# A change to a kernel

A Trainium2 kernel in raw Bass. Each change is traced through the code before it is run; then its result is given, and at the end why.

## The inputs

The reference program's inputs, by name, type and shape:

~~~text
L0_attn_x: float32 [4, 2048, 256]
L0_attn_Wqkv: float32 [768, 256]
L0_attn_bqkv: float32 [768]
L0_attn_Wpre: float32 [16, 16]
L0_attn_Wpost: float32 [16, 16]
L0_attn_Wout: float32 [256, 256]
L0_attn_bout: float32 [256]
L0_ffn_ln_gamma: float32 [256]
L0_ffn_ln_beta: float32 [256]
L0_ffn_mu: float32 [256, 16, 16]
L0_ffn_scale: float32 [1]
L0_ffn_w1: float32 [16, 256, 64]
L0_ffn_b1: float32 [16, 64]
L0_ffn_w2: float32 [16, 64, 256]
L0_ffn_b2: float32 [16, 256]
~~~

## The kernel

This version passes the check below. Parts that the changes do not touch are left out, as marked.

~~~python
from contextlib import ExitStack
import math
import concourse.bass as bass
from concourse import mybir
import numpy as np
F32 = mybir.dt.float32
F32R = mybir.dt.float32r
F16 = mybir.dt.float16
I32 = mybir.dt.int32
ALU = mybir.AluOpType
ACT = mybir.ActivationFunctionType
X = mybir.AxisListType.X
P = 128
B, N, DIM = 4, 2048, 256
H, HD = 16, 16
HALF = HD // 2
KT = DIM // P
QI = P // H
HQ = QI // 2
HP = P // 2
TI = 16
NIT = N // (TI * QI)
TG = 8
GI = TG * QI
JT = N // P
NC = 4
CW = N // NC
NP = NC // 2
KQ = 2 * KT
JC = JT // NC
JH = JT // 2
LC = 3
NL = LC * CW
N2 = N // 2
GQ = H // 4
E, S, HID = 16, 16, 64
ES = E * S
EP = E // 2
PSCALE = 1024.0
LIFT = 14
RLIFT = 24
MDROP = PSCALE * 2.0 ** -RLIFT
ASCALE, KSCALE = 256.0, 16.0
SSCALE = 1.0 / (ASCALE * KSCALE)
LN_EPS = 1e-5
NORM_EPS2 = 1e-24
MAGIC = 1597463007.0
LOW = -3.0e38
NEWTON = 3
FIRST = dict(bias=1, y=4, residual=10, root1=(11, 4))
LATER = dict(norm=2, root2=(3, 4), turn_u=5, logits=6, keep=10, weigh=10, combine=10, turn_c=11)
LATER_END = dict(norm=2, root2=(3, 2), turn_u=6, logits=7, keep=8, weigh=8, combine=8, turn_c=9)
WHOLE = dict(bias=1, y=4, residual=5, root1=(6, 2), norm=11, root2=(12, 2), turn_u=13, logits=14, keep=15,
             weigh=15, combine=15, turn_c=15)
def in_work(it):
    if it == NIT:
        return []
    if it == NIT - 1:
        return [(it - 2, LATER_END), (it - 1, WHOLE)]
    return [(r, at) for r, at in ((it - 2, LATER), (it - 1, FIRST)) if r >= 0]
def seq_layer(nc, x, xT, wqk, wv, bqk, bv, wpre, wpost, imask, wout, bout, gamma, beta, mu, scale,
              w1, b1, w2, b2, cos_t, sin_t, ident_d, out):
    ctx = ExitStack()
    with ctx:
        def sb(name, shape, dt=F32):
            return ctx.enter_context(nc.sbuf_tensor(name, shape, dt))
        def sem(name):
            return ctx.enter_context(nc.semaphore(name))
        d_x1 = nc.dram_tensor("d_x1", (B, NIT, P, DIM), F32).ap()
        d_xn = nc.dram_tensor("d_xn", (B, NIT, P, DIM), F32).ap()
        d_lg = nc.dram_tensor("d_lg", (B, NIT, P, ES), F32).ap()
        d_ct = nc.dram_tensor("d_ct", (B, NIT, P, KT, P), F32).ap()
        big = sb("big", [P, JT * H * GI])
        PT = big[:, :].bitcast(F16).rearrange("p (j g s i) -> p j g s i", j=JT, g=H, s=2)
        KH = sb("KH", [P, KQ, NP, CW], F16)
        KL = sb("KL", [P, KQ, NP, CW], F16)
        V = sb("V", [P, JT, H, 2, HD], F16)
        Q = sb("Q", [P, KT, N])
        AX = sb("AX", [P, TG, KQ, 2, P], F16)
        at = sb("at", [P, KT, P])
        pr = sb("pr", [P, 2, N])
        ph = sb("ph", [P, 2, N], F16)
        pl = sb("pl", [P, 2, N], F16)
        rh = sb("rh", [P, 4, 2, HP], F16)
        rl = sb("rl", [P, 4, 2, HP], F16)
        rt = sb("rt", [P, HP])
        wpre_s = sb("wpre_s", [P, H])
        wpre_q = sb("wpre_q", [P, H])
        wpost_s = sb("wpost_s", [P, H])
        imask_s = sb("imask_s", [P, QI])
        bqk_s = sb("bqk_s", [P, 6])
        bv_s = sb("bv_s", [P, DIM])
        wout_s = sb("wout_s", [P, GQ, DIM])
        bout_s = sb("bout_s", [P, DIM])
        gamma_s = sb("gamma_s", [P, DIM])
        beta_s = sb("beta_s", [P, DIM])
        scale_s = sb("scale_s", [P, 1])
        mu_s = sb("mu_s", [P, KT, ES])
        ident = sb("ident", [P, P])
        ones = sb("ones", [P, P])
        top = sb("top", [P, 2, 2])
        nb = sb("nb", [P, 2, 2])
        sums = sb("sums", [P, 2, 2])
        nm = sb("nm", [P, 2])
        ff = sb("ff", [P, 2, 2])
        ws = sb("ws", [P, 2, 2])
        rc = sb("rc", [P, 2])
        tot = sb("tot", [P, 2])
        rr = sb("rr", [P, 2, 2])
        rp = sb("rp", [P, 2, HP])
        ot = sb("ot", [P, GQ, P])
        xr = sb("xr", [P, DIM])
        xb = sb("xb", [P, DIM])
        t1 = sb("t1", [P, DIM])
        x1 = sb("x1", [P, DIM])
        xn = sb("xn", [P, DIM])
        t2 = sb("t2", [P, DIM])
        xuT = sb("xuT", [P, KT, P])
        lg = sb("lg", [P, ES])
# ... lines 120 to 138 left out
        def part(n):
            nonlocal o
            v = big[:, o:o + n]
            o += n
            return v
# ... lines 144 to 155 left out
        XN = part(JT * (DIM + 1)).rearrange("p (r d) -> p r d", r=JT)
        LG = pr[:, :, :].rearrange("p a n -> p (a n)").rearrange("p (r e) -> p r e", r=JT)
        CT = part(JT * ES).rearrange("p (r e) -> p r e", r=JT)
        MB = part(ES)
# ... lines 160 to 162 left out
        SO = part(KT * DIM).rearrange("p (k d) -> p k d", k=KT)
        HB = part(EP * S).rearrange("p (a s) -> p a s", a=EP)
# ... lines 165 to 172 left out
        psS = ctx.enter_context(nc.psum_tensor("psS", [P, NC, CW], F32))
        psP = ctx.enter_context(nc.psum_tensor("psP", [P, 2, CW], F32))
        psO = ctx.enter_context(nc.psum_tensor("psO", [P, CW], F32))
        psM = ctx.enter_context(nc.psum_tensor("psM", [P, CW], F32))
# ... lines 177 to 179 left out
        s_gone = sem("s_gone")
        s_w = sem("s_w")
        s_xT = [sem("s_xT0"), sem("s_xT1")]
        s_k = sem("s_k")
        s_q = sem("s_q")
        s_raw = sem("s_raw")
        s_v = sem("s_v")
        s_vc = sem("s_vc")
        s_vh = sem("s_vh")
        s_vl = sem("s_vl")
        s_rk = sem("s_rk")
        s_kh = sem("s_kh")
        s_rq = sem("s_rq")
        s_er = sem("s_er")
        s_kp = sem("s_kp")
        s_A = sem("s_A")
        s_ax = [sem(f"s_ax{k}") for k in range(TG)]
        s_S = sem("s_S")
        s_mx = sem("s_mx")
        s_exp = sem("s_exp")
        s_nb = sem("s_nb")
        s_nm = sem("s_nm")
        s_ws = sem("s_ws")
        s_f = sem("s_f")
        s_tot = sem("s_tot")
        s_rec = sem("s_rec")
        s_r0 = sem("s_r0")
        s_rh = sem("s_rh")
        s_rp = sem("s_rp")
        s_rl = sem("s_rl")
        s_ph = sem("s_ph")
        s_pl = sem("s_pl")
        s_plg = sem("s_plg")
        s_D = sem("s_D")
        s_mh = sem("s_mh")
        s_ml = sem("s_ml")
        s_F = sem("s_F")
        s_oc = sem("s_oc")
        s_xr = sem("s_xr")
        s_xb = sem("s_xb")
        s_y = sem("s_y")
        s_dv = sem("s_dv")
        s_nw = sem("s_nw")
# ... lines 223 to 225 left out
        s_x1 = sem("s_x1")
        s_xn = sem("s_xn")
        s_xuT = sem("s_xuT")
        s_xuTc = sem("s_xuTc")
        s_L = sem("s_L")
        s_Lc = sem("s_Lc")
        s_nrm = sem("s_nrm")
        s_E = sem("s_E")
        s_C = sem("s_C")
        s_CT = sem("s_CT")
        s_CTc = sem("s_CTc")
        s_st = sem("s_st")
        s_ld = sem("s_ld")
        s_ldc = sem("s_ldc")
        s_mp = sem("s_mp")
        s_md = sem("s_md")
        s_ma = sem("s_ma")
        s_out = sem("s_out")
        FROM_ONE = [s_A, s_nb, s_nm, s_ws, s_f, s_tot, s_rec, s_r0, s_rp, s_rh, s_rl, s_pl, s_plg, s_D, s_F, s_y, s_mx, s_exp, s_ph,
                    s_mh, s_ml, s_oc, s_CTc, s_t1, s_xb, s_st, s_nw, s_out, s_er]
        block = ctx.enter_context(nc.Block())
        wpost_2 = wpost.rearrange("(p two) g -> p two g", two=2)[:, 0, :]
        imask_2 = imask.rearrange("(p two) i -> p two i", two=2)[:, 0, :]
        CONSTS = [(wpre_s[:, :], wpre), (wpost_s[0:HP, :], wpost_2), (wpost_s[HP:P, :], wpost_2),
                  (imask_s[0:HP, :], imask_2), (imask_s[HP:P, :], imask_2), (bqk_s[:, 0:4], bqk),
                  (bqk_s[0:HP, 4:6], bqk[HP:P, 2:4]), (bqk_s[HP:P, 4:6], bqk[0:HP, 2:4]),
                  (bv_s[:, :], bv), (wout_s[:, :, :], wout), (bout_s[:, :], bout),
                  (gamma_s[:, :], gamma), (beta_s[:, :], beta), (scale_s[:, :], scale),
                  (mu_s[:, :, :], mu), (ident[:, :], ident_d)]
        def apart(e):
            e.sem_inc(s_carry, 1)
        def barrier(e, k):
            e.drain().then_inc(s_gone, 1)
            e.wait_ge(s_gone, 5 * k)
            apart(e)
        LEAD = TG - 1
        NW_DMA = 8 * 16
        NW = 8 * NEWTON + 1
        MP_MAXT, MP_MB, MP_SLOTS = 1, 2, 3
        MP_SIT, MP_H, MP_SO = 4, 5, 6
        MP = 6 + JT
        MD_CM, MD_DG = 1, 2
        MD_MB = 3
        MD_SUB = 4
        MD_REC, MD_SI, MD_SIT, MD_HB, MD_HZ, MD_SO = 9, 10, 11, 12, 13, 14
        MD_ROW = MD_SO
        MD_OUT = MD_ROW + 2 * JT + 1 + 3 + 4 * NEWTON
        MD = MD_OUT + 4
        MA = 6
        @block.sync
        def _(sp):
            for dst, src in CONSTS:
                sp.dma_start(dst, src).then_inc(s_const, 16)
            def tables():
                sp.dma_start(wqk_s, wqk).then_inc(s_w, 16)
                sp.dma_start(wv_s, wv).then_inc(s_w, 16)
                sp.dma_start(cos_s, cos_t).then_inc(s_w, 16)
                sp.dma_start(sin_s, sin_t).then_inc(s_w, 16)
                for half in range(2):
                    rows = slice(half * HP, (half + 1) * HP)
                    for dst, src in ((cosk, cos_t), (sink, sin_t)):
                        by_pair = src[rows, :].rearrange("p (c two n) -> p c two n", c=NP, two=2)
                        sp.dma_start(dst[rows, :, :], by_pair[:, :, half, :]).then_inc(s_w, 16)
            def keys_load(b, c):
                sp.dma_start(xT_s[c % 2], xT[b][:, :, c * CW:(c + 1) * CW]).then_inc(s_xT[c % 2], 16)
# ... lines 291 to 294 left out
            for b in range(B):
# ... lines 296 to 299 left out
                def row_load(r):
                    R = b * NIT + r
                    sp.wait_ge(s_xb, R + 1)
                    sp.dma_start(xr[:, :], x[b][r]).then_inc(s_xr, 16)
                def store_normed(r):
                    R = b * NIT + r
                    sp.wait_ge(s_x1, R + 1)
                    sp.dma_start(d_x1[b][r], x1[:, :]).then_inc(s_st, 16)
                    sp.wait_ge(s_xn, R + 1)
                    sp.dma_start(d_xn[b][r], xn[:, :]).then_inc(s_st, 16)
                def store_routed(r):
                    R = b * NIT + r
                    sp.wait_ge(s_Lc, R + 1)
                    sp.dma_start(d_lg[b][r], lg[:, :]).then_inc(s_st, 16)
                    sp.wait_ge(s_CTc, R + 1 + 1)
                    sp.dma_start(d_ct[b][r], cT[:, :, :]).then_inc(s_st, 16)
                def exchange(it, t):
                    T = (b * NIT + it) * TI + t
                    k8 = t % TG
                    sp.wait_ge(s_A, T * 4 + 4 + 1)
                    for half in range(2):
                        mine, other = slice(half * HP, (half + 1) * HP), slice((1 - half) * HP, (2 - half) * HP)
                        sp.dma_start(AX[mine, k8, KT:KQ, :, :], AX[other, k8, 0:KT, :, :]).then_inc(s_ax[k8], 16)
# ... lines 323 to 338 left out
                last = NIT - 1
                sp.wait_ge(s_A, tiles * 4 + 1)
                sp.dma_start(w1_s, w1).then_inc(s_ld, 16)
                sp.dma_start(w2_s, w2).then_inc(s_ld, 16)
                sp.wait_ge(s_st, (b + 1) * (64 * NIT) - 64 + 1)
                sp.wait_ge(s_pl, tiles * 2 + 1)
                sp.wait_ge(s_plg, tiles + 1)
                sp.dma_start(LG[:, 0:last, :], d_lg[b][0:last].rearrange("r p e -> p r e")).then_inc(s_ld, 16)
                sp.wait_ge(s_F, (b + 1) * (2 * NIT * NC) + NC)
                sp.dma_start(XN[:, 0:last, 0:DIM], d_xn[b][0:last].rearrange("r p d -> p r d")).then_inc(s_ld, 16)
                sp.dma_start(b1_s, b1).then_inc(s_ld, 16)
# ... lines 350 to 352 left out
                R = b * NIT + last
# ... lines 354 to 373 left out
        def _(g):
            for s_ in FROM_ONE:
                g.sem_inc(s_, 1)
            g.sem_inc(s_F, NC - 1)
            g.memset(ones[:, :], 1.0).then_inc(s_setup, 1)
            barrier(g, 1)
            with g.Fori(0, B) as b:
                for c in range(NC):
# ... lines 382 to 395 left out
                    g.wait_ge(s_rq, base + 5)
                    g.tensor_tensor(Q[:, 1, n], tc, td, ALU.add).then_inc(s_rq, 1)
                g.wait_ge(s_rq, b * (6 * NC) + 6 * NC)
                g.wait_ge(s_kp, (b + 1) * (4 * NC))
                apart(g)
                def mixq(it, t, fresh):
                    T = (b * NIT + it) * TI + t
                    if not fresh:
                        g.wait_ge(s_S, T * 2 - (TG - 1) * 2)
                    g.wait_ge(s_A, T * 4 + 1)
                    for h in range(2):
                        i0 = it * (TI * QI) + (t * QI + h * HQ)
                        v = at[:, :, h * HP:(h + 1) * HP].rearrange("p k (g i) -> p k g i", g=H)
                        apart(g)
                        g.tensor_tensor(v, Q[:, :, bass.ds(i0, HQ)].unsqueeze(2).broadcast_to([P, KT, H, HQ]),
                                        wpre_q[:, :].unsqueeze(1).unsqueeze(3).broadcast_to([P, KT, H, HQ]),
                                        ALU.mult).then_inc(s_A, 1)
                def mixq_high(it, t):
                    T = (b * NIT + it) * TI + t
                    g.wait_ge(s_A, T * 4 + 2 + 1)
                    apart(g)
                    g.tensor_copy(AX[:, t % TG, 0:KT, 0, :], at[:, :, :]).then_inc(s_A, 1)
                def mixq_low(it, t):
                    T = (b * NIT + it) * TI + t
                    g.wait_ge(s_A, T * 4 + 3 + 1)
                    g.tensor_tensor(AX[:, t % TG, 0:KT, 1, :], at[:, :, :], AX[:, t % TG, 0:KT, 0, :],
                                    ALU.subtract).then_inc(s_A, 1)
                def add_bias(r):
                    R = b * NIT + r
                    g.wait_ge(s_xr, R * 16 + 16)
                    g.wait_ge(s_t1, R + 1)
                    g.tensor_tensor(xb[:, :], xr[:, :], bout_s[:, :], ALU.add).then_inc(s_xb, 1)
                def newton(r, n0, n1, v, y, z, last):
                    R = b * NIT + r
                    for n in range(n0, n1):
# ... lines 431 to 438 left out
                        elif m == 2:
                            apart(g)
                            g.tensor_scalar(z, z, -0.5, 1.5, ALU.mult, ALU.add).then_inc(s_nw, 1)
                        else:
                            g.tensor_tensor(y, y, z, ALU.mult).then_inc(s_nw, 1)
                def root1(r, n0, n1):
                    if n0 == 0 < n1:
                        g.wait_ge(s_seed, b * NIT + r + 1)
                    newton(r, n0, n1, vr[:, :], yr[:, :], zr[:, :], -1)
                def root2(r, n0, n1):
                    if n0 == 0 < n1:
                        g.wait_ge(s_sq, b * NIT + r + 1)
                    newton(r, 4 * NEWTON + n0, 4 * NEWTON + n1, vq[:, :], yq[:, :], zq[:, :], NW - 1)
# ... lines 452 to 466 left out
                def low(T, t, early):
                    g.wait_ge(s_ph, T * 2 + 2 + 1)
                    if not early:
                        g.wait_ge(s_D, (T - 1) * 2 + 1)
                    g.tensor_tensor(pl[:, t % 2, NL:N], pr[:, t % 2, NL:N], ph[:, t % 2, NL:N],
                                    ALU.subtract).then_inc(s_plg, 1)
                def lower_bound(T, t):
                    p = t % 2
                    g.wait_ge(s_nb, T * 2 + 2 + 1)
                    apart(g)
                    g.tensor_scalar(nm[:, p:p + 1], nb[:, p, 0:1], nb[:, p, 1:2], None, ALU.min).then_inc(s_nm, 1)
                def total(T, t):
                    p = t % 2
                    g.wait_ge(s_exp, T * 2 + 2 + 1)
                    g.wait_ge(s_f, T + 1 + 1)
                    g.tensor_tensor(ws[:, p, :], sums[:, p, :], ff[:, p, :], ALU.mult).then_inc(s_ws, 1)
                    g.wait_ge(s_ws, T + 1 + 1)
                    g.tensor_tensor(tot[:, p:p + 1], ws[:, p, 0:1], ws[:, p, 1:2], ALU.add).then_inc(s_tot, 1)
                def weights(T, t):
                    p = t % 2
                    g.wait_ge(s_rec, T + 1 + 1)
                    g.tensor_tensor(rr[:, p, :], ff[:, p, :], rc[:, p:p + 1].broadcast_to([P, 2]), ALU.mult)\
                     .then_inc(s_r0, 1)
                def post(T, t):
                    g.wait_ge(s_r0, T + 1 + 1)
                    g.wait_ge(s_rl, T + 1)
                    apart(g)
                    g.tensor_tensor(rp[:, :, :], rt[:, :].unsqueeze(1).broadcast_to([P, 2, HP]),
                                    rr[:, t % 2, :].unsqueeze(2).broadcast_to([P, 2, HP]), ALU.mult).then_inc(s_rp, 1)
                def post_high(T, t, early):
                    g.wait_ge(s_rp, T + 1 + 1)
                    if not early:
                        g.wait_ge(s_D, (T - 3) * 2 + 1)
                    apart(g)
                    g.tensor_copy(rh[:, t % 4, :, :], rp[:, :, :]).then_inc(s_rh, 1)
                def post_low(T, t):
                    g.wait_ge(s_rh, T + 1 + 1)
                    g.tensor_tensor(rl[:, t % 4, :, :], rp[:, :, :], rh[:, t % 4, :, :],
                                    ALU.subtract).then_inc(s_rl, 1)
                def slot(it, t, first, live=True):
                    T = (b * NIT + it) * TI + t
# ... lines 508 to 531 left out
                    for r, at in in_work(it):
                        if t == at.get("bias"):
                            add_bias(r)
                    roots(it, t, 3)
# ... lines 536 to 548 left out
        def _(a):
            barrier(a, 1)
            with a.Fori(0, B) as b:
                for c in range(NC):
                    if c >= 2:
                        a.wait_ge(s_rq, b * (6 * NC) + 6 * (c - 1))
                    for f in range(2):
                        a.wait_ge(s_q, b * (2 * NC) + 2 * c + f + 1)
                        a.activation(raw[c % 2][:, f, :], psS[:, f, :], ACT.Identity,
                                     bias=bqk_s[:, f:f + 1]).then_inc(s_raw, 1)
                    if c == 0:
                        a.wait_ge(s_out, b * 64 + 1)
                    for h in range(2):
                        n_v = b * (2 * NC) + 2 * c + h
                        a.wait_ge(s_vc, n_v + 1)
                        a.activation(V[:, JC * c + 2 * h:JC * c + 2 * h + 2, :, 0, :], vb[h], ACT.Copy).then_inc(s_vh, 1)
                    for k, kr in enumerate((kr0, kr1)):
                        a.wait_ge(s_rk, b * (4 * NC) + 4 * c + 1 + k)
                        a.activation(KH[:, c % 2 * KT + k, c // 2, :], kr, ACT.Copy,
                                     scale=KSCALE).then_inc(s_kh, 1)
                def bound(T, t, h):
                    p = t % 2
                    a.wait_ge(s_mx, T * 2 + h + 1 + 1)
                    a.activation(nb[:, p, h:h + 1], top[:, p, h:h + 1], ACT.Copy, bias=LIFT * math.log(2.0),
                                 scale=-SSCALE).then_inc(s_nb, 1)
                def exps(T, t, h, early):
                    p = t % 2
                    a.wait_ge(s_nb, T * 2 + h + 1 + 1)
                    if not early:
                        a.wait_ge(s_pl, (T - 2) * 2 + h + 1 + 1)
                        if h == 0:
                            a.wait_ge(s_tot, T - 2 + 1 + 1)
                        else:
                            a.wait_ge(s_plg, T - 2 + 1 + 1)
                    a.activation(pr[:, p, h * N2:(h + 1) * N2], psS[:, 2 * h:2 * h + 2, :].rearrange("p c n -> p (c n)"),
                                 ACT.Exp, bias=nb[:, p, h:h + 1], scale=SSCALE,
                                 accum_out=sums[:, p, h:h + 1]).then_inc(s_exp, 1)
                def factor(T, t, early):
                    p = t % 2
                    a.wait_ge(s_nm, T + 1 + 1)
                    if not early:
                        a.wait_ge(s_r0, T - 2 + 1 + 1)
                    a.activation(ff[:, p, :], nb[:, p, :], ACT.Exp, bias=nm[:, p:p + 1], scale=-1.0).then_inc(s_f, 1)
                def mixed_high(T, t, c, Gd):
                    hf, ih = c // 2, c % 2
                    a.wait_ge(s_D, T * 2 + hf + 1 + 1)
                    if t % TG == 0:
                        a.wait_ge(s_F, Gd * NC + 2 * hf + 2)
                    i0 = (t % TG) * QI + ih * HQ
                    a.activation(PT[:, hf * JH:(hf + 1) * JH, :, 0, i0:i0 + HQ],
                                 psP[:, ih, :].rearrange("p (j g i) -> p j g i", j=JH, g=H),
                                 ACT.Copy, scale=MDROP).then_inc(s_mh, 1)
                def highs(T, t, h, early):
                    cs = slice(h * N2, (h + 1) * N2)
                    a.wait_ge(s_exp, T * 2 + h + 1 + 1)
                    if not early:
                        a.wait_ge(s_D, (T - 2) * 2 + h + 1 + 1)
                    a.activation(ph[:, t % 2, cs], pr[:, t % 2, cs], ACT.Copy).then_inc(s_ph, 1)
                def turn(r):
                    R = b * NIT + r
                    a.wait_ge(s_xuT, R + 1)
                    a.activation(xuT[:, :, :], psM[:, 0:DIM].rearrange("p (k n) -> p k n", k=KT),
                                 ACT.Copy).then_inc(s_xuTc, 1)
                def weigh(r):
                    R = b * NIT + r
                    a.wait_ge(s_nrm, R + 1)
                    a.activation(ew[:, :], lg[:, :], ACT.Exp, bias=nrm[:, 0:1], scale=1.0,
                                 accum_out=es_[:, 0:1]).then_inc(s_E, 1)
                def store_c(r):
                    R = b * NIT + r
                    a.wait_ge(s_CT, R + 1)
                    a.activation(cT[:, :, :], psM[:, 0:ES].rearrange("p (k n) -> p k n", k=KT),
                                 ACT.Copy).then_inc(s_CTc, 1)
                def slot(it, t, first, live=True):
                    T = (b * NIT + it) * TI + t
                    G = (b * NIT + it) * 2
                    early = first and t < 2
                    def mixed(c):
                        if not (first and t < 2):
                            mixed_high(T - 2, (t - 2) % TI, c, G + (t - 2) // TG)
                    mixed(0)
                    mixed(1)
                    if live:
                        bound(T, t, 0)
                        exps(T, t, 0, early)
                        highs(T, t, 0, early)
                    for r, at in in_work(it):
                        if t == at.get("weigh"):
                            weigh(r)
                    mixed(2)
                    mixed(3)
                    if live:
                        bound(T, t, 1)
                        exps(T, t, 1, early)
                        highs(T, t, 1, early)
                        factor(T, t, early)
                    for r, at in in_work(it):
                        if t == at.get("turn_u"):
                            turn(r)
                        if t == at.get("turn_c"):
                            store_c(r)
                for it in range(NIT):
                    for t in range(TI):
                        slot(it, t, it == 0)
                slot(NIT, 0, False, False)
                slot(NIT, 1, False, False)
                turn(NIT - 1)
                weigh(NIT - 1)
                store_c(NIT - 1)
                for q in range(4):
                    a.wait_ge(s_md, b * MD + MD_SUB + q + 1)
                    v = LG[:, 4 * q:4 * q + 4, :]
                    a.activation(v, v, ACT.Exp).then_inc(s_ma, 1)
                a.wait_ge(s_md, b * MD + MD_HZ)
                for e2 in range(2):
                    rows = slice(e2 * HID, (e2 + 1) * HID)
                    a.activation(HDg[rows, :, e2 * S:(e2 + 1) * S], HB[rows, :, :], ACT.Gelu)\
                        .then_inc(s_ma, 1)
                a.wait_ge(s_md, b * MD + MD_OUT)
        @block.vector
        def _(v):
            v.wait_ge(s_const, 16 * len(CONSTS))
            v.tensor_scalar(wout_s[:, :, :], wout_s[:, :, :], 1.0 / PSCALE, None, ALU.mult).then_inc(s_setup, 1)
            v.wait_ge(s_setup, 2)
            v.tensor_scalar(wpre_q[:, :], wpre_s[:, :], ASCALE * float(HD) ** -0.5, None, ALU.mult).then_inc(s_setup, 1)
            v.tensor_tensor(rt[:, :].rearrange("p (g i) -> p g i", g=H),
                            wpost_s[:, :].unsqueeze(2).broadcast_to([P, H, HQ]),
                            imask_s[:, 0:QI:2].unsqueeze(1).broadcast_to([P, H, HQ]), ALU.mult).then_inc(s_setup, 1)
            v.wait_ge(s_setup, 4)
            v.tensor_scalar(rt[:, :], rt[:, :], 2.0 ** RLIFT, None, ALU.mult).then_inc(s_setup, 1)
            v.wait_ge(s_setup, 5)
            v.sem_inc(s_setup, 1)
            sq = big[:, 0:KT * ES].rearrange("p (k e) -> p k e", k=KT)
            mv_, my, mz, mi = (big[:, 1024 + 256 * k:1280 + 256 * k] for k in range(4))
            mi = mi.bitcast(I32)
            v.tensor_tensor(sq, mu_s[:, :, :], mu_s[:, :, :], ALU.mult).then_inc(s_setup, 1)
            v.wait_ge(s_setup, 8)
            v.tensor_scalar(mv_, psM[:, 0:ES], NORM_EPS2, None, ALU.max).then_inc(s_setup, 1)
            n = 9
            def link(ins):
                nonlocal n
                ins.then_inc(s_setup, 1)
                n += 1
                v.wait_ge(s_setup, n)
            v.wait_ge(s_setup, 9)
            link(v.tensor_scalar(mi, mv_.bitcast(I32), 1, None, ALU.logical_shift_right))
            link(v.tensor_scalar(my.bitcast(I32), mi, -1.0, MAGIC, ALU.mult, ALU.add))
            for _ in range(NEWTON):
                link(v.tensor_tensor(mz, my, my, ALU.mult))
                link(v.tensor_tensor(mz, mz, mv_, ALU.mult))
                link(v.tensor_scalar(mz, mz, -0.5, 1.5, ALU.mult, ALU.add))
                link(v.tensor_tensor(my, my, mz, ALU.mult))
            link(v.tensor_tensor(mu_s[:, :, :], mu_s[:, :, :], my.unsqueeze(1).broadcast_to([P, KT, ES]), ALU.mult))
            barrier(v, 1)
            with v.Fori(0, B) as b:
                v.memset(colmax[:, :], LOW).then_inc(s_dv, 1)
                for c in range(NC):
                    v.wait_ge(s_w, b * NW_DMA + NW_DMA)
# ... lines 707 to 709 left out
                    def rope():
                        for f, (q0, q1), bias in ((0, (kc0, ks0), b0), (1, (ks1, kc1), b1_)):
                            v.wait_ge(s_k, b * (2 * NC) + 2 * c + f + 1)
                            for dst, tab in (((q0, cosk), (q1, sink)), ((q0, sink), (q1, cosk)))[f]:
                                v.scalar_tensor_tensor(out=dst, in0=psS[:, 2 + f, :], scalar=bias, in1=tab[:, pair, :],
                                                       op0=ALU.add, op1=ALU.mult).then_inc(s_kp, 1)
                        v.wait_ge(s_kp, base + 4)
                        v.tensor_tensor(kr0, kc0, ks1, ALU.subtract).then_inc(s_rk, 1)
                        v.tensor_tensor(kr1, ks0, kc1, ALU.add).then_inc(s_rk, 1)
                    def v_bias():
                        for h in range(2):
                            n_v = b * (2 * NC) + 2 * c + h
                            v.wait_ge(s_v, n_v + 1)
                            if c >= 1:
                                v.wait_ge(s_vl, n_v - 1)
                            v.tensor_tensor(vb[h].rearrange("p j g d -> p j (g d)"),
                                            psP[:, h, :].rearrange("p (j d) -> p j d", j=2),
                                            bv_s[:, :].unsqueeze(1).broadcast_to([P, 2, DIM]),
                                            ALU.add).then_inc(s_vc, 1)
                    for work in ((v_bias, rope), (rope, v_bias))[part]:
                        work()
                    for k, kr in enumerate((kr0, kr1)):
                        v.wait_ge(s_kh, b * (2 * NC) + 2 * c + k + 1)
                        v.scalar_tensor_tensor(out=KL[:, part * KT + k, pair, :], in0=kr, scalar=KSCALE,
                                               in1=KH[:, part * KT + k, pair, :],
                                               op0=ALU.mult, op1=ALU.subtract).then_inc(s_rk, 1)
                    for h in range(2):
                        n_v = b * (2 * NC) + 2 * c + h
                        vh, vl = (V[:, JC * c + 2 * h:JC * c + 2 * h + 2, :, s_, :] for s_ in range(2))
                        v.wait_ge(s_vh, n_v + 1)
                        v.tensor_tensor(vl, vb[h], vh, ALU.subtract).then_inc(s_vl, 1)
                def half_max(T, t, h):
                    v.wait_ge(s_S, T * 2 + h + 1)
                    v.tensor_reduce(top[:, t % 2, h:h + 1], psS[:, 2 * h:2 * h + 2, :].rearrange("p c n -> p (c n)"),
                                    X, ALU.max).then_inc(s_mx, 1)
                def mixed_low(T, t, c):
                    v.wait_ge(s_mh, T * NC + c + 1 + 1)
                    hf, ih = c // 2, c % 2
                    i0 = (t % TG) * QI + ih * HQ
                    js = slice(hf * JH, (hf + 1) * JH)
                    v.scalar_tensor_tensor(out=PT[:, js, :, 1, i0:i0 + HQ],
                                           in0=psP[:, ih, :].rearrange("p (j g i) -> p j g i", j=JH, g=H),
                                           scalar=MDROP, in1=PT[:, js, :, 0, i0:i0 + HQ],
                                           op0=ALU.mult, op1=ALU.subtract).then_inc(s_ml, 1)
                def out_copy(Gd, half, R, part):
                    if part == 0:
                        v.wait_ge(s_F, (Gd + 1) * NC + NC)
                        v.wait_ge(s_y, R + 1)
                    qs = slice(part * GQ // 2, (part + 1) * GQ // 2)
                    ins = v.tensor_reduce(ot[:, qs, half * GI:(half + 1) * GI],
                                          psO[:, qs.start * P:qs.stop * P].rearrange("p (q s i) -> p q i s", s=2, i=GI),
                                          X, ALU.add)
                    ins.then_inc(s_oc, 1)
                def recip(T, t):
                    p = t % 2
                    v.wait_ge(s_tot, T + 1 + 1)
                    v.reciprocal(rc[:, p:p + 1], tot[:, p:p + 1]).then_inc(s_rec, 1)
                def low(T, t, h, early):
                    cs = (slice(0, N2), slice(N2, NL))[h]
                    v.wait_ge(s_ph, T * 2 + h + 1 + 1)
                    if not early:
                        v.wait_ge(s_D, (T - 2) * 2 + h + 1 + 1)
                    v.tensor_tensor(pl[:, t % 2, cs], pr[:, t % 2, cs], ph[:, t % 2, cs], ALU.subtract)\
                        .then_inc(s_pl, 1)
                STEPS = ("stats", "aggr", "var1", "var2", "half1", "centre", "norm2", "squares", "var3", "half2")
                DV = len(STEPS)
                def done(ins):
                    ins.then_inc(s_dv, 1)
                def after(R, step):
                    v.wait_ge(s_dv, R * DV + STEPS.index(step) + 1 + b + 1)
                def residual(r):
                    R = b * NIT + r
                    v.wait_ge(s_y, R + 1 + 1)
                    v.wait_ge(s_xb, R + 1 + 1)
                    v.tensor_tensor(t1[:, :], psM[:, DIM:2 * DIM], xb[:, :], ALU.add).then_inc(s_t1, 1)
                def stats(r):
                    R = b * NIT + r
                    v.wait_ge(s_t1, R + 1 + 1)
                    done(v.bn_stats(st[:, :], t1[:, :]))
                def aggr(r):
                    R = b * NIT + r
                    after(R, "stats")
                    apart(v)
                    done(v.bn_aggr(mv[:, :], st[:, :]))
                def variances(r):
                    R = b * NIT + r
                    after(R, "aggr")
                    done(v.tensor_scalar(vr[:, 0:1], mv[:, 1:2], LN_EPS, None, ALU.add))
                    done(v.tensor_scalar(vr[:, 1:2], mv[:, 1:2], 1.0 + LN_EPS, LN_EPS * LN_EPS,
                                         ALU.mult, ALU.add))
                def halve1(r):
                    R = b * NIT + r
                    after(R, "var2")
                    done(v.tensor_scalar(ir[:, :], vr[:, :].bitcast(I32), 1, None, ALU.logical_shift_right))
                def seed1(r):
                    R = b * NIT + r
                    after(R, "half1")
                    v.tensor_scalar(yr[:, :].bitcast(I32), ir[:, :], -1.0, MAGIC, ALU.mult, ALU.add).then_inc(s_seed, 1)
                def centre(r):
                    done(v.scalar_tensor_tensor(out=t2[:, :], in0=t1[:, :], scalar=mv[:, 0:1], in1=gamma_s[:, :],
                                                op0=ALU.subtract, op1=ALU.mult))
                def norm1(r):
                    R = b * NIT + r
                    v.wait_ge(s_nw, R * NW + 4 * NEWTON + 1)
                    v.wait_ge(s_st, R * 64 + 1)
                    v.tensor_scalar(x1[:, :], t1[:, :], mv[:, 0:1], yr[:, 0:1],
                                    ALU.subtract, ALU.mult).then_inc(s_x1, 1)
                def norm2(r):
                    R = b * NIT + r
                    after(R, "centre")
                    v.scalar_tensor_tensor(out=xn[:, :], in0=t2[:, :], scalar=yr[:, 1:2], in1=beta_s[:, :],
                                           op0=ALU.mult, op1=ALU.add).then_inc(s_xn, 1)
                    v.sem_inc(s_dv, 1)
                def squares(r):
                    R = b * NIT + r
                    v.wait_ge(s_xn, R + 1)
                    done(v.tensor_tensor_reduce(out=t2[:, :], in0=xn[:, :], in1=xn[:, :], scale=1.0,
                                                scalar=0.0, op0=ALU.mult, op1=ALU.add,
                                                accum_out=tt[:, 0:1]))
                def bound(r):
                    R = b * NIT + r
                    after(R, "squares")
                    done(v.tensor_scalar(vq[:, :], tt[:, 0:1], NORM_EPS2, None, ALU.max))
                def halve2(r):
                    R = b * NIT + r
                    after(R, "var3")
                    done(v.tensor_scalar(iq[:, :], vq[:, :].bitcast(I32), 1, None, ALU.logical_shift_right))
                def seed2(r):
                    R = b * NIT + r
                    after(R, "half2")
                    v.tensor_scalar(yq[:, :].bitcast(I32), iq[:, :], -1.0, MAGIC, ALU.mult, ALU.add).then_inc(s_sq, 1)
                def keep(r):
                    R = b * NIT + r
                    v.wait_ge(s_L, R + 1)
                    v.wait_ge(s_nw, R * NW + NW + 1)
                    v.tensor_scalar(lg[:, :], psM[:, 0:ES], zq[:, 0:1], None, ALU.mult).then_inc(s_Lc, 1)
                def row_max(r):
                    R = b * NIT + r
                    v.wait_ge(s_Lc, R + 1)
                    v.tensor_reduce(nrm[:, 0:1], lg[:, :], X, ALU.max, negate=True).then_inc(s_nrm, 1)
                def column(r):
                    v.tensor_tensor(colmax[:, :], colmax[:, :], lg[:, :], ALU.max).then_inc(s_er, 1)
                def esum(r):
                    R = b * NIT + r
                    v.wait_ge(s_E, R + 1)
                    v.reciprocal(er[:, 0:1], es_[:, 0:1]).then_inc(s_er, 1)
                def combine(r):
                    R = b * NIT + r
                    v.wait_ge(s_er, R * 2 + 2 + 1)
                    v.tensor_scalar(ew[:, :], ew[:, :], er[:, 0:1], None, ALU.mult).then_inc(s_C, 1)
                def copied(it, t, first, part):
                    if t % TG == 3 and not (first and t < TG) and it < NIT:
                        out_copy((b * NIT + it) * 2 + t // TG - 1, (t // TG + 1) % 2, b * NIT + it - (1 if t < TG else 0),
                                 part)
                def rows(it, t, place):
                    for r, at in in_work(it):
# ... lines 866 to 883 left out
                        elif place == 2:
                            if t == at.get("norm"):
                                bound(r)
                                halve2(r)
                            if t == at.get("keep"):
# ... lines 889 to 898 left out
                def slot(it, t, first, live=True):
                    T = (b * NIT + it) * TI + t
# ... lines 901 to 936 left out
                v.wait_ge(s_mp, b * MP + MP_MAXT)
                v.tensor_reduce(cm, psM[:, 0:ES].rearrange("p (k n) -> p k n", k=KT), X, ALU.max).then_inc(s_md, 1)
                v.wait_ge(s_md, m0 + MD_CM)
                v.tensor_tensor(dg, ident[:, :].unsqueeze(1).broadcast_to([P, KT, P]),
                                cm.unsqueeze(2).broadcast_to([P, KT, P]), ALU.mult).then_inc(s_md, 1)
                v.wait_ge(s_mp, b * MP + MP_MB)
                v.tensor_copy(MB, psM[:, 0:ES]).then_inc(s_md, 1)
# ... lines 944 to 946 left out
                for q in range(4):
                    w = LG[:, 4 * q:4 * q + 4, :]
                    if q == 0:
                        v.memset(XN[:, :, DIM:DIM + 1], 1.0).then_inc(s_md, 1)
                    v.tensor_tensor(w, w, MB.unsqueeze(1).broadcast_to([P, 4, ES]), ALU.subtract).then_inc(s_md, 1)
                v.wait_ge(s_mp, b * MP + MP_SLOTS)
                v.reciprocal(rslot, psS[:, 0:2, DIM:DIM + 1].rearrange("p k a -> p (k a)")).then_inc(s_md, 1)
                v.wait_ge(s_md, m0 + MD_REC)
                v.tensor_tensor(si, psS[:, 0:2, 0:DIM], rslot.unsqueeze(2).broadcast_to([P, KT, DIM]),
                                ALU.mult).then_inc(s_md, 1)
                v.wait_ge(s_mp, b * MP + MP_SIT)
                v.tensor_copy(siT, psS[:, 2, :].rearrange("p (k e) -> p k e", k=KT)).then_inc(s_md, 1)
                v.wait_ge(s_mp, b * MP + MP_H)
                v.tensor_tensor(HB, psS[:, 3, 0:EP * S].rearrange("p (a s) -> p a s", a=EP),
                                b1_s.unsqueeze(2).broadcast_to([P, EP, S]), ALU.add).then_inc(s_md, 1)
                v.memset(HDg, 0.0).then_inc(s_md, 1)
                v.wait_ge(s_mp, b * MP + MP_SO)
                v.tensor_tensor(SO, psP[:, :, 0:DIM], b2_s, ALU.add).then_inc(s_md, 1)
                v.wait_ge(s_ldc, b * 32 + 32)
                for r in range(JT):
                    v.wait_ge(s_mp, b * MP + MP_SO + r + 1)
                    v.tensor_tensor(X1[:, r, :], psS[:, r % 4, 0:DIM], X1[:, r, :], ALU.add).then_inc(s_md, 1)
                    v.wait_ge(s_md, m0 + MD_ROW + 2 * r + 1)
                    v.bn_stats(sts[:, r, :], X1[:, r, :]).then_inc(s_md, 1)
# ... lines 971 to 979 left out
                def step(ins):
                    nonlocal n
                    ins.then_inc(s_md, 1)
                    n += 1
                    v.wait_ge(s_md, m0 + n)
# ... lines 985 to 999 left out
        def _(pe):
# ... lines 1001 to 1005 left out
            with pe.Fori(0, B) as b:
# ... lines 1007 to 1021 left out
                def queries(c):
                    xc = xT_s[c % 2]
                    pe.wait_ge(s_xT[c % 2], b * (8 * NC) + 16 * (c // 2) + 16)
                    for f in range(2):
                        if c >= 1:
                            pe.wait_ge(s_raw, b * (2 * NC) + 2 * (c - 1) + f + 1)
                        for k in range(KT):
                            mm = pe.matmul(psS[:, f, :], wqk_s[:, k, f * P:(f + 1) * P], xc[:, k, :],
                                           start=k == 0, stop=k == KT - 1)
                        mm.then_inc(s_q, 1)
                def values(c):
                    xc = xT_s[c % 2]
                    for h in range(2):
                        if c >= 1:
                            pe.wait_ge(s_vc, b * (2 * NC) + 2 * (c - 1) + h + 1)
                        for j in range(2):
                            for k in range(KT):
                                j0 = (2 * h + j) * P
                                mm = pe.matmul(psP[:, h, j * DIM:(j + 1) * DIM], xc[:, k, j0:j0 + P],
                                               wv_s[:, k, :], start=k == 0, stop=k == KT - 1)
                        mm.then_inc(s_v, 1)
# ... lines 1043 to 1049 left out
                def scores(T, it, t, hp, fresh):
# ... lines 1051 to 1053 left out
                    if not fresh:
                        pe.wait_ge(s_exp, (T - 1) * 2 + hp + 1 + 1)
                    steps = [(s_, K_, kq) for s_, K_ in ((0, KH), (1, KH), (0, KL)) for kq in range(KQ)]
                    for n, (s_, K_, kq) in enumerate(steps):
# ... lines 1058 to 1062 left out
                def turn(T, t, hf, fresh):
                    if hf == 0:
                        pe.wait_ge(s_rl, T + 1 + 1)
                        pe.wait_ge(s_pl, T * 2 + 1 + 1)
                    else:
                        pe.wait_ge(s_pl, T * 2 + 2 + 1)
                        pe.wait_ge(s_plg, T + 1 + 1)
                    if not fresh:
                        pe.wait_ge(s_ml, T * NC + 2 * hf + 1)
                    for j in range(JH):
                        cs = slice((hf * JH + j) * P, (hf * JH + j + 1) * P)
                        for n, (p_, r_) in enumerate(((ph, rh), (ph, rl), (pl, rh))):
                            for ih in range(2):
                                rows = slice(ih * HP, (ih + 1) * HP)
                                mm = pe.matmul(psP[:, ih, j * HP:(j + 1) * HP], p_[rows, t % 2, cs],
                                               r_[rows, t % 4, hf, :], start=n == 0, stop=n == 2,
                                               tile_position=(ih * HP, 0))
                    mm.then_inc(s_D, 1)
                def output(Tn, Gd, pieces):
                    if 0 in pieces:
                        pe.wait_ge(s_oc, Gd * 2 + 1)
                    for c in pieces:
                        pe.wait_ge(s_ml, Tn * NC - NC + c // 2 * 2 + 2 + 1)
                        for j in range(c * JC, (c + 1) * JC):
                            for q in range(GQ):
                                for w in range(4):
                                    g_ = 4 * q + w
                                    mm = pe.matmul(psO[32 * w:32 * w + 32, q * P:(q + 1) * P],
                                                   V[:, j, g_, :, :], PT[:, j, g_, :, :],
                                                   start=j == 0 and q == 0, stop=j == JT - 1,
                                                   skip_group_check=True, tile_position=(0, 32 * w))
                        mm.then_inc(s_F, 1)
                def y(r):
                    R = b * NIT + r
                    pe.wait_ge(s_oc, R * 4 + 4 + 1)
                    pe.wait_ge(s_t1, R + 1)
                    for q in range(GQ):
                        mm = pe.matmul(psM[:, DIM:2 * DIM], ot[:, q, :], wout_s[:, q, :], start=q == 0, stop=q == GQ - 1)
                    mm.then_inc(s_y, 1)
                def turn_u(r):
                    R = b * NIT + r
                    pe.wait_ge(s_xn, R + 1)
                    pe.wait_ge(s_CTc, R + 1)
                    for k in range(KT):
                        mm = pe.transpose(psM[:, k * P:(k + 1) * P], xn[:, k * P:(k + 1) * P], ident[:, :])
                    mm.then_inc(s_xuT, 1)
                def logits(r):
                    R = b * NIT + r
                    pe.wait_ge(s_xuTc, R + 1)
                    for k in range(KT):
                        mm = pe.matmul(psM[:, 0:ES], xuT[:, k, :], mu_s[:, k, :], start=k == 0, stop=k == KT - 1)
                    mm.then_inc(s_L, 1)
                def turn_c(r):
                    R = b * NIT + r
                    pe.wait_ge(s_C, R + 1)
                    for k in range(KT):
                        mm = pe.transpose(psM[:, k * P:(k + 1) * P], ew[:, k * P:(k + 1) * P], ident[:, :])
                    mm.then_inc(s_CT, 1)
                def slot(it, t, first, live=True):
                    T = (b * NIT + it) * TI + t
# ... lines 1123 to 1125 left out
                    def pieces(*which):
                        if t % TG == 2 and not (first and t < TG):
                            output(T - 2, (b * NIT + it) * 2 + t // TG - 1, which)
# ... lines 1129 to 1206 left out
def _tables():
    inv = (1.0 / np.float32(10000.0) ** (np.arange(0, HD, 2, dtype=np.float32) / np.float32(HD))).astype(np.float32)
    freqs = np.arange(N, dtype=np.float32)[:, None] * inv[None, :]
    both = []
    for f in (np.cos, np.sin):
        t = f(freqs.astype(np.float64)).astype(np.float32).T
        both.append(np.ascontiguousarray(np.tile(t, (H, 1))))
    return both
def kernel(**inputs):
# ... lines 1216 to 1221 left out
    def halves(m):
        return m.reshape(KT, P, -1).transpose(1, 0, 2)
    def wide(v):
        return np.broadcast_to(v.reshape(1, -1), (P, v.size))
    cos_t, sin_t = _tables()
    wo = np.tile(a["attn_Wout"].T.reshape(GQ, 4, 1, HD, DIM).transpose(1, 2, 3, 0, 4), (1, 2, 1, 1, 1))
    wo = wo.reshape(P, GQ, DIM)
    arrays = dict(
# ... lines 1230 to 1234 left out
        imask=np.tile(np.eye(QI, dtype=np.float32), (H, 1)),
# ... lines 1236 to 1244 left out
    args = {k: nc.dram_tensor("in_" + k, v.shape, F32, kind="ExternalInput").ap() for k, v in arrays.items()}
    out = nc.dram_tensor("out_0", (B, NIT, P, DIM), F32, kind="ExternalOutput").ap()
# ... lines 1247 to 1250 left out
~~~

## The check

Each version is built for the chip and then run in the instruction-level simulator with its race detector on. The run must end, and the outputs must be finite and agree with the reference within bounds. A version can fail by a data race, a semaphore race, a deadlock, NaN or inf, wrong values, a read of memory that it has not written, or a refusal by the build. The simulator fills memory that was never written with NaN and refuses most reads of bytes that still belong to an earlier tile. The race detector takes semaphore waits and drains, with what follows from them, as order. Queue order serves between TensorE's matmuls and transposes, except in the row-tile case below; on another engine it does not order a compute instruction's write after an earlier compute instruction's read, whatever the distance. It also counts as data races, when nothing orders them, two engines on one PSUM bank and 32-partition quadrant, reads included; two matmuls from different row tiles of one tiling mode into one bank and quadrant; and two Pool instructions in which different Q7 cores both read or both write the same 16 partitions, the cores being counted from each operand's start partition. A wait on an engine's compute instruction covers its earlier compute instructions. Most reads of SBUF or PSUM bytes last written under another tensor's name are refused, padding included.

## Change 1, to the kernel above

~~~diff
--- before.py
+++ after.py
@@ -98,7 +98,8 @@
         mu_s = sb("mu_s", [P, KT, ES])
         ident = sb("ident", [P, P])
         ones = sb("ones", [P, P])
-        top = sb("top", [P, 2, 2])
+        lift = sb("lift", [P, 1])
+        spare = sb("spare", [P, N2], F16)
         nb = sb("nb", [P, 2, 2])
         sums = sb("sums", [P, 2, 2])
         nm = sb("nm", [P, 2])
@@ -195,7 +196,6 @@
         s_A = sem("s_A")
         s_ax = [sem(f"s_ax{k}") for k in range(TG)]
         s_S = sem("s_S")
-        s_mx = sem("s_mx")
         s_exp = sem("s_exp")
         s_nb = sem("s_nb")
         s_nm = sem("s_nm")
@@ -241,7 +241,7 @@
         s_md = sem("s_md")
         s_ma = sem("s_ma")
         s_out = sem("s_out")
-        FROM_ONE = [s_A, s_nb, s_nm, s_ws, s_f, s_tot, s_rec, s_r0, s_rp, s_rh, s_rl, s_pl, s_plg, s_D, s_F, s_y, s_mx, s_exp, s_ph,
+        FROM_ONE = [s_A, s_nb, s_nm, s_ws, s_f, s_tot, s_rec, s_r0, s_rp, s_rh, s_rl, s_pl, s_plg, s_D, s_F, s_y, s_exp, s_ph,
                     s_mh, s_ml, s_oc, s_CTc, s_t1, s_xb, s_st, s_nw, s_out, s_er]
         block = ctx.enter_context(nc.Block())
         wpost_2 = wpost.rearrange("(p two) g -> p two g", two=2)[:, 0, :]
@@ -566,11 +566,6 @@
                         a.wait_ge(s_rk, b * (4 * NC) + 4 * c + 1 + k)
                         a.activation(KH[:, c % 2 * KT + k, c // 2, :], kr, ACT.Copy,
                                      scale=KSCALE).then_inc(s_kh, 1)
-                def bound(T, t, h):
-                    p = t % 2
-                    a.wait_ge(s_mx, T * 2 + h + 1 + 1)
-                    a.activation(nb[:, p, h:h + 1], top[:, p, h:h + 1], ACT.Copy, bias=LIFT * math.log(2.0),
-                                 scale=-SSCALE).then_inc(s_nb, 1)
                 def exps(T, t, h, early):
                     p = t % 2
                     a.wait_ge(s_nb, T * 2 + h + 1 + 1)
@@ -629,7 +624,6 @@
                     mixed(0)
                     mixed(1)
                     if live:
-                        bound(T, t, 0)
                         exps(T, t, 0, early)
                         highs(T, t, 0, early)
                     for r, at in in_work(it):
@@ -638,7 +632,6 @@
                     mixed(2)
                     mixed(3)
                     if live:
-                        bound(T, t, 1)
                         exps(T, t, 1, early)
                         highs(T, t, 1, early)
                         factor(T, t, early)
@@ -668,6 +661,7 @@
         @block.vector
         def _(v):
             v.wait_ge(s_const, 16 * len(CONSTS))
+            v.memset(lift[:, :], -LIFT * math.log(2.0) / SSCALE)
             v.tensor_scalar(wout_s[:, :, :], wout_s[:, :, :], 1.0 / PSCALE, None, ALU.mult).then_inc(s_setup, 1)
             v.wait_ge(s_setup, 2)
             v.tensor_scalar(wpre_q[:, :], wpre_s[:, :], ASCALE * float(HD) ** -0.5, None, ALU.mult).then_inc(s_setup, 1)
@@ -740,8 +734,12 @@
                         v.tensor_tensor(vl, vb[h], vh, ALU.subtract).then_inc(s_vl, 1)
                 def half_max(T, t, h):
                     v.wait_ge(s_S, T * 2 + h + 1)
-                    v.tensor_reduce(top[:, t % 2, h:h + 1], psS[:, 2 * h:2 * h + 2, :].rearrange("p c n -> p (c n)"),
-                                    X, ALU.max).then_inc(s_mx, 1)
+                    v.wait_ge(s_nb, T * 2 + h + 1)
+                    apart(v)
+                    v.tensor_tensor_reduce(out=spare[:, :], in0=psS[:, 2 * h:2 * h + 2, :].rearrange("p c n -> p (c n)"),
+                                           in1=lift[:, 0:1].broadcast_to([P, N2]), scale=-SSCALE, scalar=-LOW,
+                                           op0=ALU.add, op1=ALU.min,
+                                           accum_out=nb[:, t % 2, h:h + 1]).then_inc(s_nb, 1)
                 def mixed_low(T, t, c):
                     v.wait_ge(s_mh, T * NC + c + 1 + 1)
                     hf, ih = c // 2, c % 2
~~~

### Trace

1. Hunks in order.
 - SBUF: `top` goes, and `lift` [P,1] fp32 and `spare` [P,1024] fp16 arrive.
 - Semaphores: `s_mx` goes, also from `FROM_ONE`.
 - ACT: `bound` is removed with its two calls, so ACT no longer waits on `s_mx`, reads `top`, writes `nb` or increments `s_nb`.
 - Vector setup: a `memset` of `lift` with no increment.
 - Vector `half_max`: after the `s_S` wait come a wait on `s_nb` and `apart(v)`. One `tensor_tensor_reduce` then reads psS banks 2h and 2h+1 and `lift`, and writes `spare` and `nb[:, t%2, h]`, incrementing `s_nb`.

2. Space. Growth is 2048 + 4 - 16 = 2036 bytes per partition. Printed tensors:
 - big 65536, KH and KL 16384, V 16384, Q 16384, AX 16384, at 1024, pr 16384, ph and pl 16384, rh and rl 2048, rt 256: 167168.
 - Constants bv, bout, gamma, beta 4096, wout 4096, mu 2048, ident and ones 1024, smaller ones about 250: about 178700.
 - rp 512, ot 2048, six row buffers 6144, xuT and lg 2048, small ones: about 189500.
 - Lines 120 to 138 are left out; known names such as `ew`, `cT` and `colmax` suggest about 3 KiB.
 The new total is near 195000, against about 212992 usable (the Trainium skill's SBUF page gives 208 KiB). Not tight.

3. Does the arithmetic give the old bound? SSCALE = 1/4096 and `lift` = -14·0.6931·4096, about -39747. If `scale` follows `op0`, each element is (s - 39747)·(-1/4096) = -s/4096 + 9.704. Its minimum is -max(s)/4096 + 9.704, which is what ACT made with `scale=-SSCALE, bias=LIFT * math.log(2.0)`. The start value `-LOW` = 3e38 never wins a minimum. The sum near 4e4 in fp32 rounds by about 0.004 at most, or 1e-6 after scaling. `exps` and `factor` both read the same `nb`, so a small shift cancels in the normalised weights. The order (scale after op0) cannot be read from `squares`, where scale is 1.0, and the Trainium skill does not say. The `/ SSCALE` in the memset fits only that order. This stays a residual risk.

4. Operand legality. One input is PSUM and one is SBUF, within the rule of at most one PSUM tensor input (the Trainium skill's PSUM page). The input shapes agree: [P,1024] from two contiguous banks, and `lift[:, 0:1].broadcast_to([P, N2])`. `spare` is fp16 in SBUF, so the 4-byte PSUM write rule does not touch it. `accum_out` is fp32, and a minimum loses nothing by accumulation. Values of `spare` are logits plus 9.7, far below fp16's limit unless logits are in the tens of thousands. Nobody reads `spare`. No hang pair arises, for there is only one SBUF tensor input and everything starts at partition 0.

5. Is `lift` written, and ordered, before its read? The memset carries no increment and the reader is on the same engine, where program order alone would not do. After it comes the `wout_s` instruction with `.then_inc(s_setup, 1)`, then `v.wait_ge(s_setup, 2)`. The other printed early increment is Pool's `ones` memset, so 2 needs the Vector one, whose completion covers the memset. `barrier(v, 1)` also drains before the loop. Ordered.

6. Counts on `s_nb`. It starts at 1. Use n = 2T + h waits for n + 1, meaning exactly n earlier reductions:
 - T=0,h=0 waits 1 and leaves 2; `exps(0,0)` waits 2.
 - T=0,h=1 waits 2 and leaves 3; `exps(0,1)` waits 3 and `lower_bound` waits 3.
 - T=100,h=1 waits 202 and leaves 203, matching 200+1+1+1 = 203 in `exps`.
 - T=1023,h=1 waits 2048 and leaves 2049.
 The only incrementer after the barrier is Vector, and each increment is held behind the last, so no second increment can meet a wait. The same wait orders successive writes of `spare`. There is no cycle, because the wait asks only for Vector's own past.

7. Write after read on `nb`, now across engines. At T, slot t%2 was read by `exps(T-2)`, by `factor(T-2)` on ACT, and by `lower_bound(T-2)` on Pool. `half_max(T,h)` waits `s_S >= 2T+h+1`, so it follows the scores of (T,h), which waited `s_exp, (T - 1) * 2 + hp + 1 + 1`: `exps(T-1,h)` is complete. In ACT's slot, `factor(T-2)` precedes slot T-1, so it is covered. `factor(T-2)` in turn waited `s_nm, T - 2 + 1 + 1`, so Pool's read has ended. For T=2: scores(2,0) waits s_exp 4, i.e. exps(1,0), and factor(0) is earlier. That chain closes without the old `bound`.

8. The case `fresh` skips that wait. Its definition at the slot call is left out; the name and the other calls suggest the first tile of a batch. For T=256 the last readers of slot 0 are `factor(254)` and `lower_bound(254)`. Vector's end-of-batch work uses LG after ACT's `v, v, ACT.Exp`, and `esum` waits `s_E` from `weigh`, which ACT issues after the tiles. For row 15 that is after `factor(254)`. The first batch has no earlier reader. T=257 is not fresh on that reading and has the step 7 chain.

9. What else did ACT's increment of `s_nb` carry? Pool's `lower_bound` overwrites `nm[p]`, which `factor(T-2)` reads as bias. Formerly ACT's `bound(T,1)` covered it. Now `s_nb` from `half_max(T,1)` leads through `s_S` to `exps(T-1,1)`, which is later on ACT than `factor(T-2)`. Still covered. Later Pool readers of ACT results have their own waits: `total` on `s_exp` and `s_f`, and `low` on `s_ph`. `ff` is protected by `s_r0, T - 2 + 1 + 1`. Pool's slot order is partly left out, but none of these leans on `s_nb`.

10. What did ACT's `s_mx` wait carry? It covered Vector up to the same `half_max(T,h)`. `exps` now waits on exactly that instruction through `s_nb`, so coverage on ACT is unchanged. Bank sharing: Vector reads banks 2h and 2h+1 before `exps` may touch them, and the next scores wait on `s_exp`. ACT and Vector never overlap there.

11. `apart(v)` raises `s_carry` by two per tile, 2048 in all. Its declaration is left out and no printed line waits on it. Pool already uses it between waits and an instruction. Any other use of `top` or `s_mx` would lie in unprinted lines.

12. Weighing. No printed line yields a fault. The riskiest new access is Vector's write of `nb[:, t % 2, h:h + 1]` against ACT's and Pool's reads from two tiles back. It is closed by the scores' `pe.wait_ge(s_exp, (T - 1) * 2 + hp + 1 + 1)` together with `factor`'s `s_nm` wait. What remains is the builder's or simulator's treatment of the `add`/`min` form with a negative scale. The forecast is a pass.

Verdict before the run: it passes the check (chance of passing: 77 in 100).

### Result

The version passed the check. It also gave the right result on a Trainium2 chip.

## Why change 1 passed

A near version failed with a data race:

~~~text
RaceCondition: Single-core race (core 0)
WRITE(spare) without proper synchronization with prior op WRITE(spare) which is DVE instruction #72, but this WRITE is only synchronized with DVE instructions through #71.
Prior Instruction I-29518 : DVE TENSOR_TENSOR_REDUCE_ADD_MIN out=[dt.float16@spare_set:[[1024, 128], [1, 1024]], dt.float32@nb_set:[[4, 128], [1, 1]]] in=[dt.float32@psS_set:[[2048, 128], [1, 1024]], dt.float32@lift_set:[[1, 128], [0, 1024]], 300000000000000000000000000000000000000, -0.000244140625] isa_opcode=174 verify=True op_name=TENSOR_TENSOR_REDUCE_ADD_MIN rd1_en=True subdim=0 shape=CustomDveShape.TTSS imm2=0.0 row=1 perf_max=0 stateful=False 
[cut]
~~~

From that version to this one:

~~~diff
--- before.py
+++ after.py
@@ -735,4 +735,5 @@
                 def half_max(T, t, h):
                     v.wait_ge(s_S, T * 2 + h + 1)
+                    v.wait_ge(s_nb, T * 2 + h + 1)
                     apart(v)
                     v.tensor_tensor_reduce(out=spare[:, :], in0=psS[:, 2 * h:2 * h + 2, :].rearrange("p c n -> p (c n)"),
~~~

The change makes every `half_max` write all of one buffer, `out=spare[:, :]`, although nobody reads it. Two successive reductions on Vector therefore write the same bytes, and something other than queue order must separate them. `v.wait_ge(s_nb, T * 2 + h + 1)` does this. `s_nb` starts at 1 and only these reductions raise it, so at T=0, h=1 the wait asks for 2, which is the completion of the h=0 reduction. At T=100, h=1 it asks for 202, which means 201 earlier reductions.

The near version lacks just that line. Its only wait was `v.wait_ge(s_S, T * 2 + h + 1)`, which orders the reduction behind the scores and not behind the previous reduction. The message says so: `WRITE(spare)` meets a prior `WRITE(spare)` by DVE instruction #72, while the writer is synchronized only through #71. The printed text names the prior instruction and not the second; the next `half_max` is likely. The deciding rule comes from the message: program order on Vector does not order two writes. The skill pages document stale reads after writes on that engine, not this write pair, and the near version on a chip is not run.

The `nb` slots are closed separately, by the scores' wait on `s_exp` and by `factor`'s place in ACT's order.

The trace in hindsight. The forecast was right. Step 6 decided it: "The same wait orders successive writes of `spare`". Its counts recompute: 202 then 203, 2048 then 2049. Step 12 ranked the `nb` write as riskiest, while the near version broke on `spare`.

Step 8 is false in "Vector's end-of-batch work uses LG after ACT's `v, v, ACT.Exp`": the printed order is the reverse, since Vector subtracts `MB` and ACT waits `MD_SUB + q + 1`. The `s_E` leg of that step still holds. Step 4's "Values of `spare` are logits plus 9.7" has the sign wrong: by step 3 they are 9.7 minus the logits, which leaves its range argument standing. Step 8 also rested on left-out lines for `fresh`, and steps 2 and 11 leaned on left-out declarations.

The result settles step 3's doubt: scale is applied after `op0`, or the values would be wrong. It also settles that the add/min form builds and runs.

To carry over. When a reduction gains a full-size throwaway output in one shared buffer, check that each instruction waits for the previous one's completion, even on the same Vector queue and even if nobody reads the buffer.
